# A change to a kernel

A Trainium2 kernel in Tile for eight cores. Each change is traced through the code before it is run; then its result is given, and at the end why.

## The inputs

From the reference program:

~~~python
kernel_name = 'mk_conv_seq_d2_conv_nchw512_r2_df1198'
~~~

The reference program's inputs, by name, type and shape, before any split over the cores:

~~~text
x: bfloat16 [4, 256, 32, 32]
L0_conv_wq: bfloat16 [256, 256]
L0_conv_wk: bfloat16 [256, 256]
L0_conv_wv: bfloat16 [256, 256]
L0_conv_dw_kernel: bfloat16 [768, 1, 5, 5]
L0_conv_pw_kernel: bfloat16 [768, 8, 1, 1]
L0_conv_proj_kernel: bfloat16 [256, 512, 1, 1]
L0_conv_bn_gamma: bfloat16 [256]
L0_conv_bn_beta: bfloat16 [256]
L0_conv_bn_mean: bfloat16 [256]
L0_conv_bn_var: bfloat16 [256]
L1_conv_f_w: bfloat16 [256, 256]
L1_conv_f_b: bfloat16 [256]
L1_conv_g_w: bfloat16 [256, 256]
L1_conv_g_b: bfloat16 [256]
L1_conv_h_w: bfloat16 [256, 256]
L1_conv_h_b: bfloat16 [256]
L1_conv_o_w: bfloat16 [256, 256]
L1_conv_o_b: bfloat16 [256]
~~~

## The kernel

This version passes the check below.

~~~python
import ml_dtypes
import numpy as np
from concourse import bass, mybir
from concourse.kernels.custom_comms.operand import DstId, remote_transfer
from concourse.libnrt import PhysicalAddress, get_dma_mask_from_physical, logical_to_physical_core_id
BF = mybir.dt.bfloat16
F32 = mybir.dt.float32
AF = mybir.ActivationFunctionType
ALU = mybir.AluOpType
AX = mybir.AxisListType
POOL = mybir.EngineType.Pool
G8 = [list(range(8))]
BN_EPS = 1e-5
NORM_EPS = 1e-5
ATT_EPS = 1e-15
NT = 8
NG = 4
def input_shard_spec():
    return {
        "x": (("core_a", "core_b"), None, None, None),
        "L0_conv_wk": ("hbm", None),
        "L0_conv_dw_kernel": ("hbm", None, None, None),
        "L0_conv_pw_kernel": ("hbm", None, None, None),
    }
def phys(arm, rank):
    lg = arm.logical - arm.logical % 8 + rank
    return logical_to_physical_core_id(lg, arm.node_id_4, trn_type="TRN2")
def route(arm, rank):
    ph = phys(arm, rank)
    return PhysicalAddress.from_phys(ph), get_dma_mask_from_physical(phys(arm, arm.logical % 8), ph)
def mask_to_zero(arm, rank):
    return get_dma_mask_from_physical(phys(arm, rank), phys(arm, 0))
def halves(mask):
    es = [1 << e for e in range(16) if mask >> e & 1]
    return [sum(es[:len(es) // 2]), sum(es[len(es) // 2:])]
def first_engines(mask, n):
    es = [e for e in range(16) if mask >> e & 1][:n]
    return sum(1 << e for e in es)
def const_table():
    p = np.arange(128)
    ident = np.eye(128)
    mask8 = (p[:, None] // 8 == p[None, :] // 8)
    fold = (p[:, None] % 32 == np.arange(32)[None, :])
    mask32 = ((p[:, None] % 32) // 8 == np.arange(32)[None, :] // 8)
    e = np.arange(33)
    maskb = (p[:, None, None] // 32 == np.arange(4)[None, :, None]) & ((e[None, None, :] == 32) | ((p[:, None, None] % 32) // 8 == e[None, None, :] // 8))
    rep = (p[:, None] % 32 == p[None, :] % 32)
    c32 = np.arange(32)
    maskx = (p[:, None, None, None] // 32 == np.arange(4)[None, None, :, None]) & (
        c32[None, None, None, :] == 4 * np.arange(4)[None, :, None, None] + (p[:, None, None, None] % 32) // 8)
    expand = p[:, None] % 32 == p[None, :] // 8
    return np.concatenate([ident, mask8, fold, mask32, maskb.reshape(128, 132), rep, maskx.reshape(128, 512), expand], axis=1).astype(ml_dtypes.bfloat16)
def kernel(tc, ins, outs):
    nc = tc.nc
    pid = nc.partition_id()
    half = pid & 1
    with (
        tc.sbuf_pool(name="sb", bufs=1) as sb,
        tc.sbuf_pool(name="wk", bufs=2) as wkp,
        tc.psum_pool(name="ps", bufs=1) as ps,
        tc.manual_schedule(),
    ):
        body(tc, nc, pid, half, ins, outs[0], sb, wkp, ps)
def body(tc, nc, pid, half, ins, out, sb, wkp, ps):
    def T(shape, name, dt=BF):
        return sb.tile(shape, dt, name=name)
    def bank(i, shape=(128, 512), dt=F32):
        return ps.tile(list(shape), dt, name=f"bank{i}", offset=i * 2048)
    def banks2(i):
        return ps.tile([128, 2, 512], F32, name=f"banks{i}", offset=i * 2048)
    turn = {"d": 0, "b": 0}
    def D2():
        turn["d"] ^= 1
        return banks2(2 - 2 * turn["d"])
    def B1(shape=(128, 512), dt=F32):
        turn["b"] += 1
        return bank(4 + (turn["b"] - 1) % 4, shape, dt)
    mm = nc.tensor.matmul
    act = nc.scalar.activation
    V = nc.vector
    w5 = T([128, 5, 256], "w5")
    xs = T([128, 2, 1024], "xs")
    cst = T([128, 1220], "cst")
    dw = T([128, 3, 25], "dw")
    pw = T([128, 3, 8], "pw")
    tab = nc.inline_tensor(const_table(), name="ctab")
    xv = ins["x"][0].rearrange("(t p) h w -> p t (h w)", p=128)
    dwv = ins["L0_conv_dw_kernel"].rearrange("(h t d) o a b -> t h d (o a b)", t=3, d=8)
    pwv = ins["L0_conv_pw_kernel"].rearrange("(h t d) i a b -> t h d (i a b)", t=3, d=8)
    nc.sync.dma_start(out=w5[:, 0:2, :], in_=ins["L0_conv_wq"].rearrange("(s p) c -> p s c", p=128))
    nc.scalar.dma_start(out=cst[:, 0:288], in_=tab[:, 0:288])
    nc.gpsimd.dma_start(out=pw[:, 1, :], in_=pwv[1])
    nc.gpsimd.dma_start(out=dw[:, 1, :], in_=dwv[1])
    nc.sync.dma_start(out=w5[:, 2, :], in_=ins["L0_conv_wk"][:, :])
    nc.scalar.dma_start(out=w5[:, 3:5, :], in_=ins["L0_conv_wv"].rearrange("(s p) c -> p s c", p=128))
    nc.sync.dma_start(out=xs[:, :, 0:512], in_=xv[:, :, 0:512])
    nc.scalar.dma_start(out=xs[:, :, 512:1024], in_=xv[:, :, 512:1024])
    for t in (2, 0):
        nc.sync.dma_start(out=pw[:, t, :], in_=pwv[t])
        nc.sync.dma_start(out=dw[:, t, :], in_=dwv[t])
    nc.scalar.preload_act_table_set("natural_log_exp_and_others")
    nc.sync.dma_start(out=cst[:, 288:1220], in_=tab[:, 288:1220])
    wn = {}
    for k in ("f", "g", "h", "o"):
        wn[k] = T([128, 2, 256], "w_" + k)
        nc.sync.dma_start(out=wn[k][:], in_=ins[f"L1_conv_{k}_w"].rearrange("(t p) c -> p t c", p=128))
    projn = T([128, 2, 512], "projn")
    nc.sync.dma_start(out=projn[:], in_=ins["L0_conv_proj_kernel"].rearrange("(t p) k a b -> p t (k a b)", p=128))
    vec = {}
    for k in ("L0_conv_bn_var", "L0_conv_bn_gamma", "L0_conv_bn_mean", "L0_conv_bn_beta", "L1_conv_f_b", "L1_conv_h_b", "L1_conv_o_b"):
        vec[k] = T([128, 2], "v_" + k)
        nc.sync.dma_start(out=vec[k][:], in_=ins[k].rearrange("(t p) -> p t", p=128))
    ident = cst[:, 0:128]
    mask8 = cst[:, 128:256]
    fold = cst[:, 256:288]
    mask32 = cst[:, 288:320]
    maskb = cst[:, 320:452].rearrange("p (c m) -> p c m", m=33)
    rep = cst[:, 452:580]
    maskx = cst[:, 580:1092].rearrange("p (r m) -> p r m", r=4)
    expand = cst[:, 1092:1220]
    eps_bn = T([128, 1], "eps_bn", F32)
    eps_at = T([128, 1], "eps_at", F32)
    warm = T([128, 512], "warm")
    V.memset(warm[:], 0.0)
    V.memset(eps_bn[:], BN_EPS)
    V.memset(eps_at[:], ATT_EPS)
    pads = [T([128, 36, 2, 18], f"pad{t}") for t in range(3)]
    W = [T([128, 6, 6, 2, 2, 32], f"W{t}") for t in range(3)]
    VT = T([128, NT, 129], "VT")
    VTc = T([128, 8, 4, 33], "VTc")
    PO = nc.gpsimd
    def clear(t, e):
        e.memset(W[t][:, 5, :, 0, :, :], 0.0)
        e.memset(W[t][:, 0, :, 1, :, :], 0.0)
        e.memset(W[t][:, :, 5, :, 0, :], 0.0)
        e.memset(W[t][:, :, 0, :, 1, :], 0.0)
        e.memset(pads[t][:, 0:2, :, :], 0.0)
        e.memset(pads[t][:, 34:36, :, :], 0.0)
        e.memset(pads[t][:, :, :, 0:1], 0.0)
        e.memset(pads[t][:, :, :, 17:18], 0.0)
    clear(1, V)
    clear(2, PO)
    wps = B1()
    for _ in range(8):
        mm(wps[:], warm[:, 0:128], warm[:], start=True, stop=True)
    pwf = T([128, 3, 16, 8], "pwf")
    pwT = T([128, 3, 32], "pwT")
    def pointwise(ts):
        pwp = B1()
        for t in ts:
            V.tensor_tensor(
                pwf[:, t, :, :],
                pw[:, t, :].unsqueeze(1).to_broadcast([128, 16, 8]),
                mask8.rearrange("p (g c) -> p g c", c=8),
                ALU.mult,
            )
            mm(pwp[:, t * 32:(t + 1) * 32], pwf[:, t, :, :].rearrange("p g c -> p (g c)"), fold, start=True, stop=True)
        step = ts[1] - ts[0] if len(ts) > 1 else 1
        V.tensor_copy(pwT[:, ts[0]:ts[-1] + 1:step, :], pwp[:, 0:96].rearrange("p (t m) -> p t m", m=32)[:, ts[0]:ts[-1] + 1:step, :])
    def phase(t, py, px):
        return W[t][:, py:py + 5, px:px + 5, py, px, :]
    def taps(t, engs):
        V.tensor_tensor(
            phase(t, 0, 0),
            dw[:, t, :].rearrange("p (a b) -> p a b", b=5).unsqueeze(3).to_broadcast([128, 5, 5, 32]),
            pwT[:, t, :].unsqueeze(1).unsqueeze(1).to_broadcast([128, 5, 5, 32]),
            ALU.mult,
        )
        for i, e in enumerate(engs):
            dst = phase(t, (i + 1) // 2, (i + 1) % 2)
            if e == "a":
                act(dst, phase(t, 0, 0), AF.Copy)
            elif e == "v":
                V.tensor_copy(dst, phase(t, 0, 0))
            else:
                PO.tensor_copy(dst, phase(t, 0, 0))
    qr = T([128, 1024], "qr")
    def qkv(t, engs):
        for h in range(2):
            ps = B1()
            for ct in range(2):
                mm(ps[:], WT[:, ct, t, :], xs[:, ct, h * 512:(h + 1) * 512], start=ct == 0, stop=ct == 1)
            dst = pads[t][:, 2 + 16 * h:18 + 16 * h, :, 1:17]
            src = ps[:].rearrange("p (a x b) -> p a b x", x=16, b=2)
            if engs[h] == "a":
                act(dst, src, AF.Copy)
            else:
                V.tensor_copy(dst, src)
    def conv(t, acc, lo, hi):
        for k in range(lo, hi):
            iy, ix = divmod(k, 6)
            for r in range(4):
                mm(
                    acc[r // 2][:, r % 2, 0:256],
                    W[t][32 * r:32 * r + 32, iy, ix, :, :, :].rearrange("p a b m -> p (a b m)"),
                    pads[t][32 * r:32 * r + 32, iy:iy + 31:2, ix % 2, ix // 2:ix // 2 + 16],
                    start=k == 0,
                    stop=k == 35,
                )
    pointwise([1])
    taps(1, "vvp")
    clear(0, PO)
    PO.memset(VT[:, :, 128:129], 1.0)
    PO.memset(VTc[:, :, :, 32:33], 1.0)
    WT = T([128, 2, 3, 128], "WT")
    for ct in range(2):
        tp = B1((128, 1024), BF)
        for s in range(5):
            nc.tensor.transpose(tp[:, s * 128:(s + 1) * 128], w5[:, s, ct * 128:(ct + 1) * 128], ident)
        act(
            WT[:, ct, :, :].rearrange("p t (h d) -> p t h d", d=8),
            tp[:, bass.ds(half * 256, 384)].rearrange("p (h t d) -> p t h d", t=3, d=8),
            AF.Copy,
        )
    for _ in range(3):
        mm(wps[:], warm[:, 0:128], warm[:], start=True, stop=True)
    qkv(1, "av")
    qkv(2, "aa")
    qkv(0, "aa")
    kacc = [D2(), D2()]
    conv(1, kacc, 0, 18)
    pointwise([0, 2])
    taps(2, "pva")
    kk = T([128, 32, 2, 16], "kk")
    vv = T([128, 32, 2, 16], "vv")
    V.tensor_scalar(kk[:], pads[1][:, 2:34, :, 1:17], 0.0, None, ALU.max)
    V.tensor_copy(vv[:], pads[2][:, 2:34, :, 1:17])
    conv(1, kacc, 18, 36)
    for b in range(2):
        V.tensor_scalar(qr[:].rearrange("p (a x b) -> p a b x", x=16, b=2)[:, :, b, :], pads[0][:, 2:34, b, 1:17], 0.0, None, ALU.max)
    kc = T([128, 4, 256], "kc")
    act(kc[:, 0:2, :], kacc[0][:, :, 0:256], AF.Relu)
    V.tensor_scalar(kc[:, 2:4, :], kacc[1][:, :, 0:256], 0.0, None, ALU.max)
    KT = T([128, NT, 128], "KT")
    for dst, src in ((KT[:], kk), (VT[:, :, 0:128], vv)):
        tp = B1((128, 1024), BF)
        for nt in range(NT):
            nc.tensor.transpose(tp[:, nt * 128:(nt + 1) * 128], src[:, nt * 4:nt * 4 + 4, :, :].rearrange("p a b x -> p (a b x)"), ident)
        if src is kk:
            V.tensor_copy(dst, tp[:].rearrange("p (n m) -> p n m", m=128))
        else:
            act(dst, tp[:].rearrange("p (n m) -> p n m", m=128), AF.Copy)
    taps(0, "pva")
    vacc = [D2(), D2()]
    conv(2, vacc, 0, 12)
    sps = B1()
    for nt in range(NT):
        mm(sps[:, 0:129], KT[:, nt, :], VT[:, nt, :], start=nt == 0, stop=nt == NT - 1)
    Sm = T([128, 128], "Sm")
    Sk = T([128, 128], "Sk")
    ksum = T([128, 1], "ksum", F32)
    V.tensor_copy(ksum[:], sps[:, 128:129])
    V.tensor_tensor(Sm[:], sps[:, 0:128], mask8, ALU.mult)
    V.tensor_scalar(Sk[:], mask8, ksum[:], None, ALU.mult)
    conv(2, vacc, 12, 36)
    vc = T([128, 4, 256], "vc")
    act(vc[:, 0:2, :], vacc[0][:, :, 0:256], AF.Copy)
    V.tensor_copy(vc[:, 2:4, :], vacc[1][:, :, 0:256])
    raw_mine = T([128, 1024], "raw_mine")
    lnd = T([128, 1024], "lnd", F32)
    rden = T([128, 1024], "rden")
    nps = []
    for h in range(2):
        sl = slice(h * 512, (h + 1) * 512)
        dps = B1()
        mm(dps[:], Sk[:], qr[:, sl], start=True, stop=True)
        act(lnd[:, sl], dps[:], AF.Ln, bias=eps_at[:])
        act(rden[:, sl], lnd[:, sl], AF.Exp, scale=-1.0)
        nps.append(B1())
        mm(nps[h][:], Sm[:], qr[:, sl], start=True, stop=True)
        V.tensor_tensor(raw_mine[:, sl], nps[h][:], rden[:, sl], ALU.mult)
    def tokens(src, evac):
        tp = B1((128, 1024), BF)
        for r in range(4):
            for j in range(2):
                i = 2 * r + j
                nc.tensor.transpose(tp[:, i * 128:(i + 1) * 128], src[:, r, j * 128:(j + 1) * 128], ident)
        evac(tp)
    KTc = T([128, 8, 128], "KTc")
    tokens(kc, lambda tp: V.tensor_copy(KTc[:].rearrange("p i m -> p (i m)"), tp[:]))
    qacc = [D2(), D2()]
    conv(0, qacc, 0, 12)
    tokens(vc, lambda tp: V.tensor_copy(VTc[:, :, :, 0:32], tp[:].rearrange("p (i c m) -> p i c m", i=8, c=4)))
    lnv = T([128, 2], "lnv", F32)
    inv = T([128, 2], "inv", F32)
    shift = T([128, 2], "shift", F32)
    act(lnv[:], vec["L0_conv_bn_var"][:], AF.Ln, bias=eps_bn[:])
    act(inv[:], lnv[:], AF.Exp, scale=-0.5)
    V.tensor_tensor(inv[:], inv[:], vec["L0_conv_bn_gamma"][:], ALU.mult)
    V.tensor_tensor(shift[:], inv[:], vec["L0_conv_bn_mean"][:], ALU.mult)
    V.tensor_tensor(shift[:], vec["L0_conv_bn_beta"][:], shift[:], ALU.subtract)
    projs = T([128, 2, 512], "projs")
    projT = T([128, 4, 256], "projT")
    for cot in range(2):
        V.tensor_scalar(projs[:, cot, :], projn[:, cot, :], inv[:, cot:cot + 1], None, ALU.mult)
    conv(0, qacc, 12, 20)
    scp = [B1(), B1()]
    for r in range(4):
        for j in range(2):
            mm(scp[r // 2][:, (r % 2) * 132:(r % 2) * 132 + 132], KTc[:, 2 * r + j, :],
               VTc[:, 2 * r + j, :, :].rearrange("p c m -> p (c m)"), start=j == 0, stop=j == 1)
    scm = T([128, 4, 4, 33], "scm")
    for k in range(2):
        V.tensor_tensor(scm[:, 2 * k:2 * k + 2, :, :], scp[k][:, 0:264].rearrange("p (r c m) -> p r c m", r=2, c=4),
                        maskb.unsqueeze(1).to_broadcast([128, 2, 4, 33]), ALU.mult)
    conv(0, qacc, 20, 28)
    ppt = B1((128, 1024), BF)
    for cot in range(2):
        for kt in range(4):
            nc.tensor.transpose(ppt[:, kt * 256 + cot * 128:kt * 256 + cot * 128 + 128], projs[:, cot, kt * 128:(kt + 1) * 128], ident)
    ppv = ppt[:].rearrange("p (s m) -> p s m", s=2)
    act(projT[:, 0:4:2, :], ppv[:, :, bass.ds(half * 256, 256)], AF.Copy)
    act(projT[:, 1:4:2, :], ppv[:, :, bass.ds(half * -256 + 256, 256)], AF.Copy)
    scf = B1()
    for c in range(4):
        mm(scf[:, 0:132], rep, scm[:, :, c, :], start=c == 0, stop=c == 3)
    Smc = T([128, 4, 32], "Smc")
    Skx = T([128, 4, 128], "Skx")
    scv = scf[:, 0:132].rearrange("p (r m) -> p r m", r=4)
    V.tensor_copy(Smc[:], scv[:, :, 0:32])
    V.tensor_tensor(Skx[:], scv[:, :, 32:33].to_broadcast([128, 4, 128]), maskx, ALU.mult)
    conv(0, qacc, 28, 32)
    conv(0, qacc, 32, 36)
    qc = T([128, 4, 256], "qc")
    act(qc[:, 0:2, :], qacc[0][:, :, 0:256], AF.Relu)
    V.tensor_scalar(qc[:, 2:4, :], qacc[1][:, :, 0:256], 0.0, None, ALU.max)
    rawpeer = T([128, 1024], "rawpeer")
    convpeer = [T([128, 512], f"convpeer{h}") for h in range(2)]
    outb = [T([128, 2, 4, 256], f"outb{g}") for g in range(4)]
    conv_mine = [T([128, 512], f"conv_mine{h}") for h in range(2)]
    with tc.collective(
        replica_groups=G8,
        shared_outs=[rawpeer[:]] + [c[:] for c in convpeer] + [o[:] for o in outb],
        sems=8,
    ) as cc:
        def pair_send(sem, src, dst):
            for arm in tc.SwitchCoreId([POOL], n=512):
                r = arm.logical % 8
                pa, m = route(arm, r ^ 1)
                cc.remote_dma_fused([remote_transfer(dst_ids=[DstId(pa.rid, pa.pnc)], dma_engine_mask=m, remote_sem=sem.sem, src=src, dst=dst)])
        pair_send(cc.sems[0], raw_mine[:], rawpeer[:])
        cc.wait_inc(cc.sems[0], 16, acquire=[rawpeer[:]])
        y = T([128, 2, 1024], "y")
        st = T([128, 2, 2, 6], "st", F32)
        mv = T([128, 2, 2], "mv", F32)
        rstd = T([128, 2], "rstd", F32)
        yp = [[None, None], [None, None]]
        def plain(h, cot):
            cs = slice(cot * 128, (cot + 1) * 128)
            ts = slice(h * 512, (h + 1) * 512)
            p = yp[h][cot] = bank(((4, 6), (7, 5))[h][cot])
            mm(p[:], ident, xs[:, cot, ts], start=True, stop=False)
            mm(p[:], projT[:, 0, cs], raw_mine[:, ts], start=False, stop=False)
            mm(p[:], projT[:, 1, cs], rawpeer[:, ts], start=False, stop=False)
        def conv_part(h, cot, src, k):
            mm(yp[h][cot][:], projT[:, 2 + k, cot * 128:(cot + 1) * 128], src[:], start=False, stop=k == 1)
        plain(0, 0)
        dn = bank(5)
        for r in range(4):
            mm(dn[:, 0:256], Skx[:, r, :], qc[:, r, :], start=r == 0, stop=r == 3)
        nd = [D2(), D2()]
        for c in range(4):
            for r in range(4):
                mm(nd[c // 2][32 * r:32 * r + 32, c % 2, 0:256], Smc[32 * c:32 * c + 32, r, :], qc[32 * c:32 * c + 32, r, :], start=True, stop=True)
        lnc = T([128, 256], "lnc", F32)
        rdc = T([128, 256], "rdc")
        num = T([128, 2, 2, 256], "num", F32)
        act(lnc[:], dn[:, 0:256], AF.Ln, bias=eps_at[:])
        act(rdc[:], lnc[:], AF.Exp, scale=-1.0)
        V.tensor_copy(num[:, 0, :, :], nd[0][:, :, 0:256])
        act(num[:, 1, :, :], nd[1][:, :, 0:256], AF.Copy)
        plain(0, 1)
        for c in range(4):
            mm(nd[c // 2][:, c % 2, 256:512], expand[32 * c:32 * c + 32, :], rdc[32 * c:32 * c + 32, :], start=True, stop=True)
        owT = T([128, 2, 256], "owT")
        otp = bank(5, (128, 1024), BF)
        for cot in range(2):
            for kt in range(2):
                nc.tensor.transpose(otp[:, kt * 256 + cot * 128:kt * 256 + cot * 128 + 128], wn["o"][:, cot, kt * 128:(kt + 1) * 128], ident)
        act(owT[:].rearrange("p t m -> p (t m)"), otp[:, 0:512], AF.Copy)
        plain(1, 0)
        plain(1, 1)
        for h in range(2):
            for k in range(2):
                V.tensor_tensor(conv_mine[h][:].rearrange("p (y a x b) -> p a b y x", a=2, x=16, b=2)[:, k, :, :, :],
                                num[:, k, :, h * 128:(h + 1) * 128].rearrange("p b (y x) -> p b y x", x=16),
                                nd[k][:, :, 256 + h * 128:384 + h * 128].rearrange("p b (y x) -> p b y x", x=16), ALU.mult)
        for arm in tc.SwitchCoreId([POOL], n=512):
            pa, m = route(arm, arm.logical % 8 ^ 1)
            for h in range(2):
                cc.remote_dma_fused([remote_transfer(dst_ids=[DstId(pa.rid, pa.pnc)], dma_engine_mask=m, remote_sem=cc.sems[1 + h].sem,
                                                     src=conv_mine[h][:], dst=convpeer[h][:])])
        for h in range(2):
            cc.wait_inc(cc.sems[1 + h], 16, acquire=[convpeer[h][:]])
        conv_part(0, 0, conv_mine[0], 0)
        ohT = T([128, 2, 256], "ohT")
        ohp = bank(0)
        for ct in range(2):
            for kt in range(2):
                mm(ohp[:, ct * 256:(ct + 1) * 256], wn["h"][:, kt, ct * 128:(ct + 1) * 128], owT[:, kt, :], start=kt == 0, stop=kt == 1)
        act(ohT[:].rearrange("p t m -> p (t m)"), ohp[:], AF.Copy)
        tiny = bank(1)
        for t in range(2):
            for kt in range(2):
                mm(tiny[:, t:t + 1], wn["g"][:, kt, t * 128:(t + 1) * 128], vec["L1_conv_f_b"][:, kt:kt + 1], start=kt == 0, stop=kt == 1)
        for t in range(2):
            for kt in range(2):
                mm(tiny[:, 2 + t:3 + t], owT[:, kt, t * 128:(t + 1) * 128], vec["L1_conv_h_b"][:, kt:kt + 1], start=kt == 0, stop=kt == 1)
        Aw = T([128, 2, 256], "Aw")
        aps = bank(2)
        for ct in range(2):
            for ot in range(2):
                mm(aps[:, ct * 256:(ct + 1) * 256], wn["f"][:, ot, ct * 128:(ct + 1) * 128], wn["g"][:, ot, :], start=ot == 0, stop=ot == 1)
        act(Aw[:].rearrange("p t m -> p (t m)"), aps[:], AF.Copy)
        gfb = T([128, 2], "gfb", F32)
        obias = T([128, 2], "obias", F32)
        V.tensor_copy(gfb[:], tiny[:, 0:2])
        V.tensor_tensor(obias[:], tiny[:, 2:4], vec["L1_conv_o_b"][:], ALU.add)
        rstd_ln = T([128, 2], "rstd_ln", F32)
        mu = T([128, 2], "mu")
        As = T([128, 2, 256], "As")
        def close(h, cot):
            conv_part(h, cot, convpeer[h], 1)
            V.bn_stats(st[:, cot, h, :], yp[h][cot][:])
        def evac(h, cot):
            act(y[:, cot, h * 512:(h + 1) * 512], yp[h][cot][:], AF.Identity, bias=shift[:, cot:cot + 1])
        def aggregate(cot):
            V.bn_aggr(mv[:, cot, :], st[:, cot, :, :].rearrange("p a b -> p (a b)"))
            act(rstd_ln[:, cot:cot + 1], mv[:, cot, 1:2], AF.Ln, bias=eps_bn[:])
        def power(cot):
            act(rstd[:, cot:cot + 1], rstd_ln[:, cot:cot + 1], AF.Exp, scale=-0.5)
        def mean(cot):
            V.tensor_tensor(mu[:, cot:cot + 1], mv[:, cot, 0:1], shift[:, cot:cot + 1], ALU.add)
        def scale(cot):
            V.tensor_scalar(As[:, cot, :], Aw[:, cot, :], rstd[:, cot:cot + 1], None, ALU.mult)
        close(0, 0)
        evac(0, 0)
        conv_part(1, 0, conv_mine[1], 0)
        close(1, 0)
        evac(1, 0)
        conv_part(0, 1, conv_mine[0], 0)
        close(0, 1)
        aggregate(0)
        evac(0, 1)
        power(0)
        conv_part(1, 1, conv_mine[1], 0)
        close(1, 1)
        mean(0)
        aggregate(1)
        power(1)
        mean(1)
        scale(0)
        scale(1)
        evac(1, 1)
        spare = bank(0)
        for _ in range(2):
            mm(spare[:], warm[:, 0:128], warm[:], start=True, stop=True)
        def own(t):
            return y[:, t, :].rearrange("p (g j m) -> p g (j m)", g=4, j=2)[:, :, bass.ds(half * 128, 128)]
        ZT = T([128, NT, 256], "ZT")
        def values(n2, b, e):
            zp = bank(b)
            for i in range(2):
                nt = 2 * n2 + i
                for ct in range(2):
                    mm(zp[:, i * 256:(i + 1) * 256], y[:, ct, nt * 128:(nt + 1) * 128], ohT[:, ct, :], start=ct == 0, stop=ct == 1)
            dst = ZT[:, 2 * n2:2 * n2 + 2, :].rearrange("p i m -> p (i m)")
            if e == "v":
                V.tensor_copy(dst, zp[:])
            else:
                act(dst, zp[:], AF.Copy)
        values(0, 2, "v")
        values(1, 3, "a")
        bps = bank(1)
        U = T([128, 2, 512], "U")
        bb = T([128, 2], "bb", F32)
        bbr = T([128, 2], "bbr", F32)
        ups = [bank(6), bank(7)]
        for ct in range(2):
            for t in range(2):
                mm(ups[t][:], As[:, ct, t * 128:(t + 1) * 128], own(ct), start=ct == 0, stop=ct == 1)
            if ct == 0:
                for u in range(2):
                    for kt in range(2):
                        mm(bps[:, u:u + 1], As[:, kt, u * 128:(u + 1) * 128], mu[:, kt:kt + 1], start=kt == 0, stop=kt == 1)
        V.tensor_tensor(bb[:], gfb[:], bps[:, 0:2], ALU.subtract)
        V.tensor_tensor(bbr[:], bb[:], rstd[:], ALU.mult)
        for ks in (slice(0, 128), slice(128, 512)):
            act(U[:, 0, ks], ups[0][:, ks], AF.Identity, bias=bbr[:, 0:1], scale=rstd[:, 0:1])
            V.tensor_scalar(U[:, 1, ks], ups[1][:, ks], bb[:, 1:2], rstd[:, 1:2], ALU.add, ALU.mult)
        yob = T([128, 2, 512], "yob")
        for t in range(2):
            PO.tensor_scalar(yob[:, t, :].rearrange("p (g m) -> p g m", g=4), own(t), obias[:, t:t + 1], None, ALU.add)
        Ps = [T([128, 1024], f"P{g}") for g in range(4)]
        PTs = [T([128, 1024], f"PT{g}") for g in range(4)]
        mx = T([128, 4, 2], "mx", F32)
        nmx = T([128, 4], "nmx", F32)
        ss = T([128, 4, 2], "ss", F32)
        rs = T([128, 4], "rs", F32)
        def energy(g, b):
            ep = [bank(b), bank(b + 1)]
            for h in range(2):
                for ct in range(2):
                    mm(ep[h][:], U[:, ct, g * 128:(g + 1) * 128], y[:, ct, h * 512:(h + 1) * 512], start=ct == 0, stop=ct == 1)
                V.tensor_reduce(mx[:, g, h:h + 1], ep[h][:], AX.X, ALU.max)
            V.tensor_reduce(nmx[:, g:g + 1], mx[:, g, :], AX.X, ALU.max, negate=True)
            for h in range(2):
                act(Ps[g][:, h * 512:(h + 1) * 512], ep[h][:], AF.Exp, bias=nmx[:, g:g + 1], accum_out=ss[:, g, h:h + 1])
        def normalise(g):
            V.tensor_tensor(rs[:, g:g + 1], ss[:, g, 0:1], ss[:, g, 1:2], ALU.add)
            V.reciprocal(rs[:, g:g + 1], rs[:, g:g + 1])
            V.tensor_scalar(Ps[g][:], Ps[g][:], rs[:, g:g + 1], None, ALU.mult)
        def transpose(g, b, e):
            ptp = bank(b, (128, 1024), BF)
            for nt in range(NT):
                nc.tensor.transpose(ptp[:, nt * 128:(nt + 1) * 128], Ps[g][:, nt * 128:(nt + 1) * 128], ident)
            if e == "v":
                V.tensor_copy(PTs[g][:], ptp[:])
            else:
                act(PTs[g][:], ptp[:], AF.Copy)
        def result(g, ts, b):
            fp = bank(b)
            for t in ts:
                for nt in range(NT):
                    mm(fp[:, t * 128:(t + 1) * 128], ZT[:, nt, t * 128:(t + 1) * 128], PTs[g][:, nt * 128:(nt + 1) * 128], start=nt == 0, stop=nt == NT - 1)
            a, z = ts[0], ts[-1] + 1
            V.tensor_tensor(outb[g][:, a:z, 0, 0:128], fp[:, a * 128:z * 128].rearrange("p (t m) -> p t m", m=128), yob[:, a:z, g * 128:(g + 1) * 128], ALU.add)
        energy(0, 0)
        energy(1, 4)
        values(2, 2, "a")
        values(3, 3, "a")
        normalise(0)
        energy(2, 6)
        transpose(0, 2, "a")
        normalise(1)
        energy(3, 0)
        result(0, (0, 1), 4)
        transpose(1, 3, "v")
        normalise(2)
        result(1, (0, 1), 5)
        transpose(2, 2, "v")
        normalise(3)
        result(2, (0,), 4)
        transpose(3, 3, "v")
        result(2, (1,), 6)
        result(3, (0,), 5)
        result(3, (1,), 7)
        pieces = [(0, (0, 1)), (1, (0, 1)), (2, (0, 1)), (3, (0,)), (3, (1,))]
        for arm in tc.SwitchCoreId([POOL], n=512):
            r = arm.logical % 8
            pa, m = route(arm, 0)
            for i, (g, ts) in enumerate(pieces):
                if r:
                    ms = [m] if len(ts) == 1 else halves(m)
                    cc.remote_dma_fused([
                        remote_transfer(dst_ids=[DstId(pa.rid, pa.pnc)], dma_engine_mask=k, remote_sem=cc.sems[3 + i].sem, src=outb[g][:, t, 0, 0:128],
                                        dst=outb[g][:, t, r // 2, r % 2 * 128:r % 2 * 128 + 128])
                        for t, k in zip(ts, ms)
                    ])
                else:
                    cc.wait_inc(cc.sems[3 + i], sum(bin(mask_to_zero(arm, k)).count("1") for k in range(1, 8)), acquire=[outb[g][:, ts[0]:ts[-1] + 1, :, :]])
    ov = out.rearrange("b (t p) h w -> p t b (h w)", p=128)
    with tc.If(pid == 0):
        for g in range(NG):
            for t in range(2):
                nc.sync.dma_start(out=ov[:, t, :, g * 256:(g + 1) * 256], in_=outb[g][:, t, :, :])
~~~

## The check

Each version is built for the chip and then run in the instruction-level simulator with its race detector on. The run must end, and the outputs must be finite and agree with the reference within bounds. A version can fail by a data race, a semaphore race, a deadlock, NaN or inf, wrong values, a read of memory that it has not written, or a refusal by the build. The simulator fills memory that was never written with NaN and refuses most reads of bytes that still belong to an earlier tile. Tile gives a tile its slot at its first write; tiles of one tag take their slots in the order in which the code first writes them, while other ready work may be reordered; a deadlock over slots is found when the kernel is built.

## Change 1, to the kernel above

~~~diff
--- before.py
+++ after.py
@@ -331,7 +331,7 @@
     with tc.collective(
         replica_groups=G8,
         shared_outs=[rawpeer[:]] + [c[:] for c in convpeer] + [o[:] for o in outb],
-        sems=8,
+        sems=9,
     ) as cc:
         def pair_send(sem, src, dst):
             for arm in tc.SwitchCoreId([POOL], n=512):
@@ -399,23 +399,20 @@
             for kt in range(2):
                 mm(ohp[:, ct * 256:(ct + 1) * 256], wn["h"][:, kt, ct * 128:(ct + 1) * 128], owT[:, kt, :], start=kt == 0, stop=kt == 1)
         act(ohT[:].rearrange("p t m -> p (t m)"), ohp[:], AF.Copy)
-        tiny = bank(1)
-        for t in range(2):
-            for kt in range(2):
-                mm(tiny[:, t:t + 1], wn["g"][:, kt, t * 128:(t + 1) * 128], vec["L1_conv_f_b"][:, kt:kt + 1], start=kt == 0, stop=kt == 1)
-        for t in range(2):
-            for kt in range(2):
-                mm(tiny[:, 2 + t:3 + t], owT[:, kt, t * 128:(t + 1) * 128], vec["L1_conv_h_b"][:, kt:kt + 1], start=kt == 0, stop=kt == 1)
-        Aw = T([128, 2, 256], "Aw")
-        aps = bank(2)
-        for ct in range(2):
-            for ot in range(2):
-                mm(aps[:, ct * 256:(ct + 1) * 256], wn["f"][:, ot, ct * 128:(ct + 1) * 128], wn["g"][:, ot, :], start=ot == 0, stop=ot == 1)
-        act(Aw[:].rearrange("p t m -> p (t m)"), aps[:], AF.Copy)
         gfb = T([128, 2], "gfb", F32)
         obias = T([128, 2], "obias", F32)
-        V.tensor_copy(gfb[:], tiny[:, 0:2])
-        V.tensor_tensor(obias[:], tiny[:, 2:4], vec["L1_conv_o_b"][:], ALU.add)
+        aps = [bank(1), bank(2)]
+        tiny = bank(3)
+        def product(ct):
+            for ot in range(2):
+                mm(aps[ct][:, 0:256], wn["f"][:, ot, ct * 128:(ct + 1) * 128], wn["g"][:, ot, :], start=ot == 0, stop=ot == 1)
+        def offsets():
+            for t in range(2):
+                for kt in range(2):
+                    mm(tiny[:, t:t + 1], wn["g"][:, kt, t * 128:(t + 1) * 128], vec["L1_conv_f_b"][:, kt:kt + 1], start=kt == 0, stop=kt == 1)
+            for t in range(2):
+                for kt in range(2):
+                    mm(tiny[:, 2 + t:3 + t], owT[:, kt, t * 128:(t + 1) * 128], vec["L1_conv_h_b"][:, kt:kt + 1], start=kt == 0, stop=kt == 1)
         rstd_ln = T([128, 2], "rstd_ln", F32)
         mu = T([128, 2], "mu")
         As = T([128, 2, 256], "As")
@@ -432,7 +429,7 @@
         def mean(cot):
             V.tensor_tensor(mu[:, cot:cot + 1], mv[:, cot, 0:1], shift[:, cot:cot + 1], ALU.add)
         def scale(cot):
-            V.tensor_scalar(As[:, cot, :], Aw[:, cot, :], rstd[:, cot:cot + 1], None, ALU.mult)
+            V.tensor_scalar(As[:, cot, :], aps[cot][:, 0:256], rstd[:, cot:cot + 1], None, ALU.mult)
         close(0, 0)
         evac(0, 0)
         conv_part(1, 0, conv_mine[1], 0)
@@ -443,15 +440,20 @@
         aggregate(0)
         evac(0, 1)
         power(0)
+        product(0)
         conv_part(1, 1, conv_mine[1], 0)
         close(1, 1)
+        product(1)
+        offsets()
         mean(0)
         aggregate(1)
         power(1)
+        scale(0)
         mean(1)
-        scale(0)
         scale(1)
         evac(1, 1)
+        V.tensor_copy(gfb[:], tiny[:, 0:2])
+        V.tensor_tensor(obias[:], tiny[:, 2:4], vec["L1_conv_o_b"][:], ALU.add)
         spare = bank(0)
         for _ in range(2):
             mm(spare[:], warm[:, 0:128], warm[:], start=True, stop=True)
@@ -469,9 +471,9 @@
                 V.tensor_copy(dst, zp[:])
             else:
                 act(dst, zp[:], AF.Copy)
-        values(0, 2, "v")
-        values(1, 3, "a")
-        bps = bank(1)
+        values(0, 4, "v")
+        values(1, 5, "a")
+        bps = bank(3)
         U = T([128, 2, 512], "U")
         bb = T([128, 2], "bb", F32)
         bbr = T([128, 2], "bbr", F32)
@@ -493,59 +495,92 @@
             PO.tensor_scalar(yob[:, t, :].rearrange("p (g m) -> p g m", g=4), own(t), obias[:, t:t + 1], None, ALU.add)
         Ps = [T([128, 1024], f"P{g}") for g in range(4)]
         PTs = [T([128, 1024], f"PT{g}") for g in range(4)]
-        mx = T([128, 4, 2], "mx", F32)
+        mx = T([128, 2], "mx", F32)
         nmx = T([128, 4], "nmx", F32)
         ss = T([128, 4, 2], "ss", F32)
         rs = T([128, 4], "rs", F32)
-        def energy(g, b):
-            ep = [bank(b), bank(b + 1)]
+        def energy(g, ep):
             for h in range(2):
                 for ct in range(2):
-                    mm(ep[h][:], U[:, ct, g * 128:(g + 1) * 128], y[:, ct, h * 512:(h + 1) * 512], start=ct == 0, stop=ct == 1)
-                V.tensor_reduce(mx[:, g, h:h + 1], ep[h][:], AX.X, ALU.max)
-            V.tensor_reduce(nmx[:, g:g + 1], mx[:, g, :], AX.X, ALU.max, negate=True)
-            for h in range(2):
-                act(Ps[g][:, h * 512:(h + 1) * 512], ep[h][:], AF.Exp, bias=nmx[:, g:g + 1], accum_out=ss[:, g, h:h + 1])
-        def normalise(g):
-            V.tensor_tensor(rs[:, g:g + 1], ss[:, g, 0:1], ss[:, g, 1:2], ALU.add)
-            V.reciprocal(rs[:, g:g + 1], rs[:, g:g + 1])
-            V.tensor_scalar(Ps[g][:], Ps[g][:], rs[:, g:g + 1], None, ALU.mult)
-        def transpose(g, b, e):
+                    mm(ep[h], U[:, ct, g * 128:(g + 1) * 128], y[:, ct, h * 512:(h + 1) * 512], start=ct == 0, stop=ct == 1)
+        def peak(g, ep):
+            V.tensor_reduce(nmx[:, g:g + 1], ep[:], AX.XY, ALU.max, negate=True)
+        def exponent(g, ep):
+            act(Ps[g][:], ep[:].rearrange("p a b -> p (a b)"), AF.Exp, bias=nmx[:, g:g + 1], accum_out=ss[:, g, 0:1])
+        def scaled(g, lo, hi):
+            V.tensor_scalar(Ps[g][:, lo:hi], Ps[g][:, lo:hi], rs[:, g:g + 1], None, ALU.mult)
+        def transpose(g, b, lo=0, hi=NT):
             ptp = bank(b, (128, 1024), BF)
-            for nt in range(NT):
+            for nt in range(lo, hi):
                 nc.tensor.transpose(ptp[:, nt * 128:(nt + 1) * 128], Ps[g][:, nt * 128:(nt + 1) * 128], ident)
+            return ptp
+        def keep(g, ptp, e, lo=0, hi=1024):
             if e == "v":
-                V.tensor_copy(PTs[g][:], ptp[:])
+                V.tensor_copy(PTs[g][:, lo:hi], ptp[:, lo:hi])
             else:
-                act(PTs[g][:], ptp[:], AF.Copy)
-        def result(g, ts, b):
-            fp = bank(b)
-            for t in ts:
-                for nt in range(NT):
-                    mm(fp[:, t * 128:(t + 1) * 128], ZT[:, nt, t * 128:(t + 1) * 128], PTs[g][:, nt * 128:(nt + 1) * 128], start=nt == 0, stop=nt == NT - 1)
+                act(PTs[g][:, lo:hi], ptp[:, lo:hi], AF.Copy)
+        def mix(g, t, fp, lo=0, hi=NT):
+            for nt in range(lo, hi):
+                mm(fp[:, t * 128:(t + 1) * 128], ZT[:, nt, t * 128:(t + 1) * 128], PTs[g][:, nt * 128:(nt + 1) * 128], start=nt == 0, stop=nt == NT - 1)
+        def finish(g, ts, fp):
             a, z = ts[0], ts[-1] + 1
             V.tensor_tensor(outb[g][:, a:z, 0, 0:128], fp[:, a * 128:z * 128].rearrange("p (t m) -> p t m", m=128), yob[:, a:z, g * 128:(g + 1) * 128], ALU.add)
-        energy(0, 0)
-        energy(1, 4)
-        values(2, 2, "a")
-        values(3, 3, "a")
-        normalise(0)
-        energy(2, 6)
-        transpose(0, 2, "a")
-        normalise(1)
-        energy(3, 0)
-        result(0, (0, 1), 4)
-        transpose(1, 3, "v")
-        normalise(2)
-        result(1, (0, 1), 5)
-        transpose(2, 2, "v")
-        normalise(3)
-        result(2, (0,), 4)
-        transpose(3, 3, "v")
-        result(2, (1,), 6)
-        result(3, (0,), 5)
-        result(3, (1,), 7)
-        pieces = [(0, (0, 1)), (1, (0, 1)), (2, (0, 1)), (3, (0,)), (3, (1,))]
+        values(3, 4, "a")
+        eps = {g: banks2(b) for g, b in ((0, 0), (1, 2), (3, 6))}
+        for g in (0, 1, 3):
+            energy(g, [eps[g][:, 0, :], eps[g][:, 1, :]])
+        peak(0, eps[0])
+        exponent(0, eps[0])
+        peak(1, eps[1])
+        values(2, 5, "a")
+        V.reciprocal(rs[:, 0:1], ss[:, 0, 0:1])
+        scaled(0, 0, 1024)
+        exponent(1, eps[1])
+        e2 = [bank(0), bank(1)]
+        energy(2, [e2[0][:], e2[1][:]])
+        t0 = transpose(0, 4)
+        keep(0, t0, "a")
+        for h in range(2):
+            V.tensor_reduce(mx[:, h:h + 1], e2[h][:], AX.X, ALU.max)
+        V.reciprocal(rs[:, 1:2], ss[:, 1, 0:1])
+        V.tensor_reduce(nmx[:, 2:3], mx[:], AX.X, ALU.max, negate=True)
+        scaled(1, 0, 1024)
+        for h in range(2):
+            act(Ps[2][:, h * 512:(h + 1) * 512], e2[h][:], AF.Exp, bias=nmx[:, 2:3], accum_out=ss[:, 2, h:h + 1])
+        peak(3, eps[3])
+        exponent(3, eps[3])
+        t1 = transpose(1, 5)
+        keep(1, t1, "v")
+        f0 = bank(2)
+        mix(0, 0, f0)
+        mix(0, 1, f0)
+        V.tensor_tensor(rs[:, 2:3], ss[:, 2, 0:1], ss[:, 2, 1:2], ALU.add)
+        V.reciprocal(rs[:, 2:3], rs[:, 2:3])
+        finish(0, (0, 1), f0)
+        scaled(2, 0, 512)
+        V.reciprocal(rs[:, 3:4], ss[:, 3, 0:1])
+        scaled(2, 512, 1024)
+        scaled(3, 0, 1024)
+        f1 = bank(3)
+        mix(1, 0, f1)
+        mix(1, 1, f1)
+        t2a = transpose(2, 4, 0, 4)
+        keep(2, t2a, "a", 0, 512)
+        t2b = transpose(2, 0, 4, 8)
+        finish(1, (0, 1), f1)
+        keep(2, t2b, "v", 512, 1024)
+        t3 = transpose(3, 5)
+        keep(3, t3, "v")
+        f2 = [bank(2), bank(1)]
+        for t in range(2):
+            mix(2, t, f2[t], 0, 4)
+            mix(2, t, f2[t], 4, 8)
+            finish(2, (t,), f2[t])
+        f3 = [bank(6), bank(7)]
+        for t in range(2):
+            mix(3, t, f3[t])
+            finish(3, (t,), f3[t])
+        pieces = [(0, (0, 1)), (1, (0, 1)), (2, (0,)), (2, (1,)), (3, (0,)), (3, (1,))]
         for arm in tc.SwitchCoreId([POOL], n=512):
             r = arm.logical % 8
             pa, m = route(arm, 0)
~~~

### Trace

1. Hunks in order.
 - `sems=8` becomes `sems=9`.
 - `Aw` and its ScalarE copy go. The `wn["f"]`×`wn["g"]` product moves to `aps = [bank(1), bank(2)]`, 256 columns each, and `tiny` moves from bank 1 to bank 3. All are written inside functions called later.
 - `scale` reads `aps[cot][:, 0:256]` instead of `Aw`.
 - The calls are interleaved. `gfb` and `obias` are evaluated after `evac(1, 1)`.
 - `values(0)` and `values(1)` go to banks 4 and 5, and `bps` to bank 3.
 - Attention is rewritten: `eps` tiles of two banks at 0, 2 and 6; `e2` in banks 0 and 1; `mx` [128,2]; transposes split; results in banks 2, 3, 1, 6, 7.
 - `pieces` has six entries.

2. Is bank 1, 2 or 3 still in use by `nd` when `product` or `offsets` writes? `D2` alternates `banks2(0)` and `banks2(2)`. After kacc, vacc and qacc, six calls, `nd` is again `banks2(0)` and `banks2(2)`. Its last readers are `num` and the `conv_mine` multiplies, which come before `conv_part(0, 0, ...)`. The first write of `aps[0]` is `product(0)`, after `power(0)`. A tile takes its slot at that write, and every `nd` reader precedes it in program order. No stale owner remains.

3. Are the accumulation groups sound? `product(ct)` runs ot=0 with start and ot=1 with stop into 256 fp32 columns, 1 KiB of one bank. The two ct values sit in different banks. `offsets` has four column groups in bank 3: columns 0, 1, 2, 3, each run as kt=0 start, then kt=1. The next `start` clears written-bits across the bank but not data, as the Trainium skill's PSUM page states, and each earlier column is already complete. The open group in `yp[1][1]` is in bank 5, untouched by `product(0)`.

4. Is `scale` legal and fed? `V.tensor_scalar(As[:, cot, :], aps[cot][:, 0:256], rstd[:, cot:cot + 1], ...)` has one PSUM tensor and one [P,1] fp32 SBUF scalar. `scale(0)` follows `product(0)` and `power(0)`; `scale(1)` follows `product(1)` and `power(1)`. The values equal the old ones without the bf16 rounding of `Aw`. `mean(0)` and `mean(1)` both precede `bps`, which reads `mu`.

5. `gfb` and `obias`: their source `tiny` is written by `offsets()` after `close(1, 1)`. Both Vector reads come before `bps = bank(3)` is first written, in the `ct == 0` trip of the `ups` loop. `bb` reads `gfb` after that, and `yob` reads `obias` after that.

6. Banks 4 and 5 for `values`: `yp` is mapped as (0,0)→4, (0,1)→6, (1,0)→7, (1,1)→5. `values(0, 4, "v")` follows `evac(0, 0)`; `values(1, 5, "a")` follows `evac(1, 1)`, and the bn_stats reads are earlier still. `ups` in banks 6 and 7 follow `evac(0, 1)` and `evac(1, 0)`. Nothing reads an old `yp` afterwards.

7. The `eps` tiles. `banks2(6)` covers bytes 12288 to 16383 of 16384, so it fits.
 - `eps[0]` replaces `spare` (bank 0) and `aps[0]` (bank 1, last read by `scale(0)`).
 - `eps[1]` replaces `aps[1]` and `bps` (last read by `bb`).
 - `eps[3]` replaces `ups`, last read by the two `U` slices.

 Each matmul output `eps[g][:, h, :]` is exactly one 512-column bank, within the one-bank rule.

8. Can one instruction read both banks? `peak` reduces [128,2,512] by `AX.XY` to [128,1] with negate, and `exponent` reads 1024 fp32 as one run. The skill's advanced-details page says trn2 reads multiple PSUM banks in a single instruction, and ScalarE's PSUM limit is 4K elements. Step 1024 is contiguous because the banks are adjacent, so `"p a b -> p (a b)"` merges. Peak is minus the maximum over both halves, as before. The `accum_out` into `ss[:, g, 0:1]` is the whole sum, so `V.reciprocal(rs[:, 0:1], ss[:, 0, 0:1])` and its twins for 1 and 3 need no addition.

9. Query group 2 keeps halves: `e2` in banks 0 and 1 is written after `exponent(0, eps[0])`, the last reader of `eps[0]`. Two reductions fill `mx[:, 0]` and `mx[:, 1]`, then `nmx[:, 2:3]`. The exponentials write `ss[:, 2, 0:1]` and `1:2`, and `rs[:, 2:3]` is the sum, then its reciprocal, before `scaled(2, 0, 512)`. Only group 2 uses `mx`, so sharing is absent.

10. Reuse of banks afterwards:
 - Bank 4: values(0), values(3), t0, t2a. Each is copied out before the next write.
 - Bank 5: values(1), values(2), t1, t3, likewise.
 - Bank 2: `f0` after `exponent(1)`, then `f2[0]` after `finish(0, ...)`.
 - Bank 3: `f1` after `exponent(1)`.
 - Bank 0: `t2b` after the first `e2` exponential. Bank 1: `f2[1]` after the second.
 - Banks 6 and 7: `f3` after `exponent(3)`.

 No handle is read after its successor's first write.

11. Do the split transposes read unwritten bytes? `transpose(2, 4, 0, 4)` writes columns 0:512 and `keep` reads 0:512. `transpose(2, 0, 4, 8)` writes 512:1024 and `keep` reads 512:1024. `mix(2, t, ..., 0, 4)` starts at nt=0; the second call continues at nt=4 without start and stops at 7. `finish(2, (1,), f2[1])` reads columns 128:256, which t=1 wrote. All four `values` calls precede `mix(0, 0, f0)`, so `ZT` is full.

12. Do the queues form a cycle? TensorE: values(3), energies 0, 1, 3, values(2), energy 2, t0. ScalarE: values(3) copy, exp 0, values(2) copy, exp 1, keep 0. Vector: peak 0, peak 1, reciprocal 0, scaled 0, the e2 maxima. Energy 2 waits on exp 0; exp 0 waits on peak 0; t0 waits on scaled 0. exp 2 follows keep 0, which follows t0. Every wait points backwards in program order, so no cycle appears.

13. Semaphores: indices 3+i for i=0..5 are 3..8, so nine suffice. A two-t piece splits the mask by `halves`, a single-t piece sends the whole mask; both total the mask's popcount per rank, and rank 0 waits for the sum over ranks 1..7. Pieces (2,(0,)) and (2,(1,)) write different t slices under different semaphores, and rank 0's acquires cover both before the output DMA.

14. Forecast: no fault found. The riskiest new access is the two-bank read by `peak` and `exponent`; the adjacent offsets in `banks2` and the one-bank matmul outputs close it. The `AX.XY` form with negate is the remaining uncertainty. The version should pass.

Verdict before the run: it passes the check (chance of passing: 88 in 100).

### Result

The version passed the check.

## Why change 1 passed

A near version deadlocked:

~~~text
concourse.bass_interp.DeadlockException: Deadlock detected!
Tile bank3_2531 (needed by I-2539, InstMatmult from kernel.py::486) is waiting for a slot of tag 'offset=6144 bytes=2048 bufs=1 align_bytes=32' of pool 'ps' (bufs=1); all of that tag's slots are held by bank3_2473.
If the tiles on a line above must be live at the same time, raise bufs= for their tag or give some of them another tag.
If tiles on the same bytes must be live at the same time, give one of them other bytes, for example with offset= or a larger ring window.
Core 0, ins I-2540, InstMatmult from kernel.py::486 deadlocked waiting for instruction I-2539, InstMatmult from kernel.py::486 to start in instruction I-2540
[cut]
~~~

From that version to this one:

~~~diff
--- before.py
+++ after.py
@@ -454,4 +454,5 @@
         evac(1, 1)
         V.tensor_copy(gfb[:], tiny[:, 0:2])
+        V.tensor_tensor(obias[:], tiny[:, 2:4], vec["L1_conv_o_b"][:], ALU.add)
         spare = bank(0)
         for _ in range(2):
@@ -491,5 +492,4 @@
             V.tensor_scalar(U[:, 1, ks], ups[1][:, ks], bb[:, 1:2], rstd[:, 1:2], ALU.add, ALU.mult)
         yob = T([128, 2, 512], "yob")
-        V.tensor_tensor(obias[:], tiny[:, 2:4], vec["L1_conv_o_b"][:], ALU.add)
         for t in range(2):
             PO.tensor_scalar(yob[:, t, :].rearrange("p (g m) -> p g m", g=4), own(t), obias[:, t:t + 1], None, ALU.add)
~~~

The likeliest place to break was bank 3, which holds `tiny` and then `bps = bank(3)`. The pool has `bufs=1`, so `bps` gets its slot at its first matmul only when every access to `tiny` is done. In this version both readers of `tiny`, `V.tensor_copy(gfb[:], tiny[:, 0:2])` and `V.tensor_tensor(obias[:], tiny[:, 2:4], ...)`, stand after `evac(1, 1)`, before any `bps` matmul, so the slot is free in time.

The near version differs only in the `obias` line, which it places after `yob = T(...)`. There, `bps` is written first in the `ct == 0` trip, `bb` reads `bps`, and the `U` line on Vector reads `bb`; the late `obias` read of `tiny` follows these on Vector. The first `bps` matmul therefore waits for a read queued behind instructions that need `bps`. The message fits: `bank3_2531`, needed by an `InstMatmult`, waits for tag `offset=6144`, held by `bank3_2473`. By the diffs' line numbers, line 486 of the near version is the `bps` matmul, and `tiny` is the only earlier tile made by `bank(3)`, so the two tiles are `bps` and `tiny`; the message does not name the reader. The rule comes from the message and the slot rule of the check: a one-slot tile must lose its last reader before its successor's first write, in the scheduled order.

The trace in hindsight. Step 5 decided it: both reads of `tiny` "come before `bps = bank(3)` is first written", the order the near version breaks. One detail is false: step 8's "Step 1024". The two halves of an `eps` tile lie 512 fp32 elements (2048 bytes) apart, and 1024 is the length of the merged run; the merge itself holds. Recounted: semaphores 3 to 8 need 9; `banks2(6)` ends at byte 16383; bank 3 passes through `nd`, `tiny`, `bps`, `eps[1]`, `f1`. Step 12 follows TensorE, ScalarE and Vector only from values(3) onward, so the `bps` region rests on step 5 and not on a queue walk. The pass settles the builder's acceptance of `AX.XY` with negate, which step 14 left open; it says nothing about the chip.

To carry over. When a PSUM tile moves to a bank with one slot, check that each read of the old tile, on each engine's queue, stands before the successor's first write and before anything that depends on that write.
